# A change to a kernel

A Trainium2 kernel in raw Bass. Each change is traced through the code before it is run; then its result is given, and at the end why.

## The inputs

The reference program's inputs, by name, type and shape:

~~~text
x: float32 [4, 512, 512]
ctx_2048: float32 [4, 1024, 512]
mask_BxS2_bf1: bool [4, 1024]
L0_attn_wq_comp: float32 [512, 128]
L0_attn_wq_up: float32 [128, 2048]
L0_attn_wk: float32 [512, 128]
L0_attn_wv: float32 [512, 128]
L0_attn_q_norm_w: float32 [128]
L0_attn_k_norm_w: float32 [128]
L0_attn_sink_logit: float32 [16]
L0_attn_out_w1: float32 [4, 512, 512]
L0_attn_out_w2: float32 [2048, 512]
L0_xattn_Wq: float32 [512, 512]
L0_xattn_Wk: float32 [512, 128]
L0_xattn_Wv: float32 [512, 128]
L0_xattn_Wo: float32 [512, 512]
L0_ffn_w_gate: float32 [2048, 512]
L0_ffn_w_up: float32 [2048, 512]
L0_ffn_w_down: float32 [512, 2048]
~~~

## The kernel

This version passes the check below. Parts that the changes do not touch are left out, as marked.

~~~python
import concourse.bass as bass
from concourse import mybir
from contextlib import ExitStack
F32 = mybir.dt.float32
F32R = mybir.dt.float32r
BF16 = mybir.dt.bfloat16
U8 = mybir.dt.uint8
U32 = mybir.dt.uint32
ALU = mybir.AluOpType
ACT = mybir.ActivationFunctionType
AXX = mybir.AxisListType.X
P = 128
B, T, D = 4, 512, 512
DC = D // P
TILES = B * T // P
TPB = T // P
# ... lines 17 to 25 left out
F = 2048
FFN_CHUNKS = 24
MAGIC = 1.5 * 2.0 ** 23
# ... lines 29 to 37 left out
class CrossFetch:
    def __init__(self, nc, stack, shared, ctx_t, wq, wk, wv):
        def sem(name):
            return stack.enter_context(nc.semaphore("x_" + name))
# ... lines 42 to 61 left out
def decoder_layer(nc, ins, out):
# ... lines 63 to 66 left out
    with ExitStack() as stack:
        shared = stack.enter_context(nc.sbuf_tensor("shared", [P, 9216], F32))
        ident = stack.enter_context(nc.sbuf_tensor("ident", [P, P], F32))
        ident_bf = stack.enter_context(nc.sbuf_tensor("ident_bf", [P, P], BF16))
# ... lines 71 to 90 left out
def phase_self_attention(nc, x_rows, x1_rows, wq_comp, wq_up, wk, wv, q_norm_w, k_norm_w, sink,
                         w1t, w2, c_rope, c_window, c_ident, shared, w_mean, ident, ident_bf, rows, x1_stored, ffn_w, ffn_quant, ffn_total, fetch):
    with ExitStack() as stack:
        def sb(name, shape, dt=F32):
            return stack.enter_context(nc.sbuf_tensor("a_" + name, shape, dt))
        def ps(name, shape=(P, 512)):
            return stack.enter_context(nc.psum_tensor("a_" + name, list(shape), F32))
        sems = []
        def sem(name):
            sems.append(stack.enter_context(nc.semaphore("a_" + name)))
            return sems[-1]
# ... lines 102 to 186 left out
        stats_ready, mv_ready, var_ready, rstd_ready, bias_ready, h_ready = (
# ... lines 188 to 412 left out
        def _(dve):
# ... lines 414 to 423 left out
            for c in CS:
# ... lines 425 to 452 left out
                if t is not None:
# ... lines 454 to 456 left out
                    cols = slice(t % TPB * P, t % TPB * P + P)
# ... lines 458 to 493 left out
                if 0 <= c - 1 < STEPS:
# ... lines 495 to 498 left out
                    dve.tensor_tensor(out=pT_own[:, :].rearrange("p (a b) -> p a b", a=G1), in0=ps_pT[:, :].rearrange("p (a b) -> p a b", a=G1),
                                      in1=own_part, op=ALU.mult).then_inc(pT_own_ready, 1)
                    if len(blocks(k // 4)) == 2:
                        dve.tensor_tensor(out=pT_prev[:, :].rearrange("p (a b) -> p a b", a=G1), in0=ps_pT[:, :].rearrange("p (a b) -> p a b", a=G1),
                                          in1=prev_part, op=ALU.mult).then_inc(pT_prev_ready, 1)
                if 0 <= c + 2 < STEPS:
                    k = c + 2
                    dve.wait_ge(q_sq_ready, k + 1)
                    dve.tensor_reduce(out=q_ss[:, k % 2, :], in_=q_sq[:, :, :], axis=AXX, op=ALU.add).then_inc(q_ss_ready, 1)
                    dve.wait_ge(q_ss_ready, k + 1)
                    dve.tensor_scalar(q_ss[:, k % 2, :], q_ss[:, k % 2, :], P * EPS_RMS, None, ALU.add).then_inc(q_eps_ready, 1)
# ... lines 510 to 513 left out
                    if c in (8, 16, 24):
                        m = c // 8 - 1
                        dve.wait_ge(f_part_ready, 8 * m + 8)
                        dve.tensor_reduce(out=f_sum[:, m:m + 1], in_=f_part[:, 8 * m:8 * m + 8], axis=AXX, op=ALU.add).then_inc(f_sum_ready, 1)
                    if c in (14, 22, 30):
                        m = c // 8 - 1
                        dve.wait_ge(f_all_in, 16 * (m + 1))
                        dve.tensor_reduce(out=f_total[:, m:m + 1], in_=f_all[:, m, :], axis=AXX, op=ALU.add).then_inc(f_total_ready, 1)
# ... lines 522 to 530 left out
        def _(pool):
            pool.wait_ge(const_ready, 4)
            pool.wait_ge(const_in, 96)
            def rotate(x, tmp, n4, heads, mul_ready, count, rope_ready):
# ... lines 535 to 537 left out
                pool.tensor_tensor(out=tmp[:, :, 0, :], in0=x[:, :, 0:ROT], in1=cos, op=ALU.mult).then_inc(mul_ready, 1)
                pool.tensor_tensor(out=tmp[:, :, 1, 0:32], in0=x[:, :, 32:64], in1=nsin, op=ALU.mult).then_inc(mul_ready, 1)
                pool.tensor_tensor(out=tmp[:, :, 1, 32:64], in0=x[:, :, 0:32], in1=psin, op=ALU.mult).then_inc(mul_ready, 1)
                pool.wait_ge(mul_ready, count)
                pool.tensor_tensor(out=x[:, :, 0:ROT], in0=tmp[:, :, 0, :], in1=tmp[:, :, 1, :], op=ALU.add).then_inc(rope_ready, 1)
            for c in CS:
                t = tile_of(c, 9)
                if t is not None:
                    pool.wait_ge(var_ready, t + 1)
                    pool.tensor_tensor(out=ln_rstd[:, :], in0=ln_var[:, :], in1=half_neg[:, 0:1], op=ALU.pow).then_inc(rstd_ready, 1)
                if 0 <= c + 2 < STEPS:
# ... lines 549 to 552 left out
                    pool.tensor_tensor(out=q_sq[:, :, :], in0=q[:, k % 2], in1=q[:, k % 2], op=ALU.mult).then_inc(q_sq_ready, 1)
# ... lines 554 to 556 left out
                if t is not None:
# ... lines 558 to 562 left out
                    pool.tensor_tensor(out=qck[:, P:], in0=qck[:, P:], in1=qk_w[:, :], op=ALU.mult).then_inc(k_w_ready, 1)
                if 0 <= c < STEPS:
                    g = c % 4
                    pool.wait_ge(neg_max_ready, 4 * c + 4)
                    pool.tensor_tensor(out=sink_arg[:, c % 2, :], in0=neg_max[:, c % 2, :], in1=sinks[:, G1 * g:G1 * g + G1],
                                       op=ALU.add).then_inc(sink_arg_ready, 1)
# ... lines 569 to 573 left out
                    pool.tensor_tensor(out=p[:, c % 2, :, :], in0=p[:, c % 2, :, :],
                                       in1=inv_den[:, c % 2, :].unsqueeze(2).to_broadcast([P, G1, P]), op=ALU.mult).then_inc(p_ready, 1)
# ... lines 576 to 580 left out
        def _(pe):
# ... lines 582 to 600 left out
            for c in CS:
# ... lines 602 to 675 left out
                if 0 <= c + 3 < STEPS:
# ... lines 677 to 684 left out
                    cols = slice(g * 512, g * 512 + 512)
                    three(ps_up[:, :], qcT_hi[:, t % 2, :], qcT_lo[:, t % 2, :], up_hi[:, cols], up_lo[:, cols], True, True)\
# ... lines 687 to 711 left out
                if 0 <= c - 3 < STEPS:
# ... lines 713 to 717 left out
                    for j in range(G1):
                        hh, cols = G1 * g + j, slice(j * P, (j + 1) * P)
                        last = three(ps_out[:, :], aT_hi[:, k % 2, cols], aT_lo[:, k % 2, cols], w12_hi[:, hh, :], w12_lo[:, hh, :],
# ... lines 721 to 727 left out
MASKED = 2.0 ** 127
HEADS = B * HX
ROWS = 3 * DH
def phase_cross_attention(nc, x1_rows, x2_rows, ctx_t, mask, wo, c_slopes, c_slope_cols, c_key_rows, c_max_rows, shared, ident, rows, x1_stored,
                          x2_stored, fetch, ffn_quant, ffn_in, ffn_x, ffn_x_in, hq_first, first_max):
    with ExitStack() as stack:
        def sb(name, shape, dt=F32):
            return stack.enter_context(nc.sbuf_tensor("x_" + name, shape, dt))
        def ps(name, shape):
            return stack.enter_context(nc.psum_tensor("x_" + name, list(shape), F32))
        sems = []
        def sem(name):
            sems.append(stack.enter_context(nc.semaphore("x_" + name)))
            return sems[-1]
# ... lines 742 to 790 left out
        stats_ready, mv_ready, var_ready, rstd_ready, bias_ready, h_ready = (
            sem(n) for n in ("stats_ready", "mv_ready", "var_ready", "rstd_ready", "bias_ready", "h_ready"))
# ... lines 793 to 830 left out
        def jobs_until(name, part, batch):
            return finished.index((name, part, batch)) + 1
# ... lines 833 to 845 left out
        def _(sp):
# ... lines 847 to 895 left out
            for j in range(2):
                sp.wait_ge(x1_stored[j], 16 * (TILES // 2))
# ... lines 898 to 958 left out
        def _(act):
# ... lines 960 to 963 left out
            def normed(b, i):
                act.wait_ge(bias_ready, TPB * b + i + 1)
                act.activation(xt[:, i, :], xt[:, i, :], ACT.Identity, scale=ln_rstd[:, i:i + 1], bias=ln_bias[:, i:i + 1])\
                    .then_inc(h_ready, 1)
            def mask_to_row(b):
# ... lines 969 to 972 left out
                for j in range(2):
                    act.activation(mask_row[32 * j:32 * j + 1, :], mask_u8[32 * j:32 * j + 1, j * 512:(j + 1) * 512], ACT.Copy,
                                   scale=MASKED, bias=-MASKED).then_inc(mask_ready, 1)
            def evacuate(name, i, b):
# ... lines 977 to 982 left out
                if name == "Q":
                    if b and i == 0:
                        act.wait_ge(q_spread[3], queries_spread(3, b - 1))
                    elif b or i == 3:
                        act.wait_ge(q_spread[i - 1], queries_spread(i - 1, b))
                    act.activation(q_hi[:, :], ps_j[:, :], ACT.Copy, scale=QSCALE).then_inc(job_hi_ready, 1)
# ... lines 989 to 1005 left out
            for i in range(TPB):
                act.wait_ge(first_norm_made, i + 1)
                bank = (ps_a[:, 0, :], ps_a[:, 1, :], ps_o[0][:, :], ps_o[1][:, :])[i]
                act.activation(hT[:, :, i * P:(i + 1) * P], bank.rearrange("p (c n) -> p c n", c=DC), ACT.Copy)\
                    .then_inc(first_hT_ready, 1)
            def first_q_hi(i):
                act.wait_ge(first_q_made, i + 1)
                act.activation(q_stage(i, 0)[0], (ps_j[:, :], ps_x[:, :])[i], ACT.Copy, scale=QSCALE).then_inc(first_q_hi_ready, 1)
            act.wait_ge(first_q_made, 1)
            for j in range(2):
                act.activation(Q[0:DH, j, :], ps_j[j * DH:(j + 1) * DH, :], ACT.Copy, scale=QSCALE).then_inc(first_heads_hi_ready, 1)
# ... lines 1017 to 1023 left out
            for c, r in UNITS:
                v, b = 4 * c + r, c // HX
                work = 0 <= c < HEADS
                if work:
# ... lines 1028 to 1032 left out
                    act.activation(p[:, v % 3, :, :], ps_b[:, :, :], ACT.Exp, scale=any_valid[:, b % 2:b % 2 + 1]).then_inc(exp_ready, 1)
# ... lines 1034 to 1053 left out
                if (c, r) == (HEADS - 2, 3):
                    act.wait_ge(first_bias_ready, 1)
                    act.wait_ge(job_made, jobs_until("Q", 3, B - 1))
                    act.activation(first_row, ffn_x[0], ACT.Identity, scale=ln_rstd[:, 0:1], bias=ln_bias[:, 0:1]).then_inc(first_row_ready, 1)
                if (c, r) == (HEADS, 0):
                    act.wait_ge(first_max_ready, 3)
                    act.activation(first_row, first_row, ACT.Copy, scale=first_max[:, 2:3], bias=MAGIC).then_inc(first_round_ready, 1)
                if (c, r) == (HEADS, 1):
                    act.wait_ge(first_round_ready, 1)
                    act.activation(hq_first[:, :], first_row, ACT.Relu, scale=-1.0, bias=clip_bias[:, :])
                if work:
# ... lines 1065 to 1067 left out
                    elif r < 2:
# ... lines 1069 to 1071 left out
        def _(dve):
            dve.memset(half_neg[:, :], -0.5).then_inc(half_ready, 1)
            dve.memset(eps[:, :], EPS_LN).then_inc(half_ready, 1)
            dve.memset(clip_bias[:, :], MAGIC + QB - 1.0).then_inc(half_ready, 1)
# ... lines 1076 to 1081 left out
            def biases(b):
                dve.wait_ge(rstd_ready, b + 1)
                for i in range(TPB):
                    dve.tensor_scalar(ln_bias[:, i:i + 1], mv[:, i, 0:1], ln_rstd[:, i:i + 1], -1.0, ALU.mult, ALU.mult)\
                        .then_inc(bias_ready, 1)
            def first_mask_to_row():
                dve.wait_ge(mask_in, 16)
                for j in range(2):
                    dve.tensor_scalar(mask_row[32 * j:32 * j + 1, :], mask_u8[32 * j:32 * j + 1, j * 512:(j + 1) * 512],
                                       MASKED, MASKED, ALU.mult, ALU.subtract).then_inc(mask_ready, 1)
# ... lines 1092 to 1094 left out
            def evacuate(name, i, b):
                done = jobs_until(name, i, b)
                dve.wait_ge(job_made, done)
                if name == "K":
                    dve.wait_ge(job_hi_ready, highs_until[(name, i, b)])
                    cols = slice(i * 512, (i + 1) * 512)
                    dve.tensor_tensor(out=k_lo[:, cols], in0=ps_j[:, :], in1=k_hi[:, cols].bitcast(F32), op=ALU.subtract)\
                        .then_inc(job_read, 1)
                if name == "Q":
                    dve.wait_ge(job_hi_ready, highs_until[(name, i, b)])
                    dve.scalar_tensor_tensor(out=q_lo[:, :], in0=ps_j[:, :], scalar=QSCALE, in1=q_hi[:, :].bitcast(F32),
                                             op0=ALU.mult, op1=ALU.subtract).then_inc(job_read, 1)
                if name == "V":
                    dve.wait_ge(job_hi_ready, highs_until[(name, i, b)])
                    at = V[:, b % 2, 4 * i:4 * i + 4, :, :]
                    dve.tensor_tensor(out=at[:, :, :, DH:2 * DH],
                                      in0=ps_j[:, :].rearrange("p (t g d) -> p t g d", g=GX, d=DH),
                                      in1=at[:, :, :, 0:DH].bitcast(F32), op=ALU.subtract).then_inc(job_read, 1)
                if name == "out":
                    residual(ps_j, TPB * b + i)
            def residual(bank, k):
                dve.wait_ge(res_in[k % 3], 16 * (k // 3 + 1))
                dve.tensor_tensor(out=x1t[:, k % 3, :], in0=bank[:, :], in1=x1t[:, k % 3, :], op=ALU.add).then_inc(job_read, 1)
            def last_residual(bank, i):
# ... lines 1119 to 1123 left out
                dve.tensor_tensor(out=last_rows(i), in0=bank, in1=last_rows(i), op=ALU.add).then_inc(job_read, 1)
# ... lines 1125 to 1135 left out
            def numerator(k):
                j, G = k % HPG, k // HPG
                dve.wait_ge(o_copied, k + 1)
                dve.tensor_tensor(out=num[j * DH:(j + 1) * DH, G % 2, :], in0=ps_o[k % 2][0:DH, :], in1=pv_lo, op=ALU.add)\
                    .then_inc(num_ready, 1)
            def inverse(G, k):
                if k == 0:
                    dve.wait_ge(den_copied, HPG * (G + 1))
                part = den[:, G % 2, k * P:(k + 1) * P]
                dve.reciprocal(part, part).then_inc(inv_ready, 1)
# ... lines 1146 to 1150 left out
            def first_k(i):
                dve.wait_ge(first_k_made, i + 1)
                dve.wait_ge(first_k_hi_ready, i + 1)
                cols = slice(i * 512, (i + 1) * 512)
                dve.tensor_tensor(out=k_lo[:, cols], in0=ps_b[:, i, :], in1=k_hi[:, cols].bitcast(F32), op=ALU.subtract)\
# ... lines 1156 to 1169 left out
            def first_q_lo(i):
                hi, lo = q_stage(i, 0)
                dve.wait_ge(first_q_hi_ready, i + 1)
                dve.scalar_tensor_tensor(out=lo, in0=(ps_j[:, :], ps_x[:, :])[i], scalar=QSCALE, in1=hi.bitcast(F32),
                                         op0=ALU.mult, op1=ALU.subtract).then_inc(first_q_ready, 1)
            dve.wait_ge(first_q_made, 1)
            for j in range(2):
                dve.wait_ge(first_heads_hi_ready, j + 1)
                dve.scalar_tensor_tensor(out=Q[2 * DH:3 * DH, j, :], in0=ps_j[j * DH:(j + 1) * DH, :], scalar=QSCALE,
                                         in1=Q[0:DH, j, :].bitcast(F32), op0=ALU.mult, op1=ALU.subtract).then_inc(first_heads_lo_ready, 1)
            first_q_lo(0)
            for c, r in UNITS:
# ... lines 1182 to 1198 left out
                if r == 2 and 0 <= c + 1 < HEADS:
                    dve.wait_ge(max_made, c + 2)
                    dve.tensor_tensor(out=Q[ROWS:ROWS + 7, (c + 1) % HX, :].rearrange("a (j n) -> a j n", j=TPB),
                                      in0=ps_x[0:7, 0:P].unsqueeze(1).to_broadcast([7, TPB, P]),
                                      in1=max_places.rearrange("a (j n) -> a j n", j=TPB), op=ALU.mult).then_inc(max_row_ready, 1)
# ... lines 1204 to 1209 left out
                if c == HEADS - 1 and r >= 2:
# ... lines 1211 to 1213 left out
                    dve.tensor_tensor(out=p_lo[:, v % 3, blocks], in0=p[:, v % 3, blocks], in1=p_hi[:, r, blocks].bitcast(F32), op=ALU.subtract)\
                        .then_inc(last_lo_ready, 1)
                if (c, r) == (HEADS - 4, 3):
                    dve.wait_ge(ffn_x_in[0], 16)
                    dve.wait_ge(h_ready, TPB * B)
                    dve.wait_ge(var_ready, B)
# ... lines 1220 to 1222 left out
                if (c, r) == (HEADS - 2, 0):
                    dve.wait_ge(first_rstd_ready, 1)
                    dve.tensor_scalar(ln_bias[:, 0:1], mv[:, 0, 0:1], ln_rstd[:, 0:1], -1.0, ALU.mult, ALU.mult).then_inc(first_bias_ready, 1)
                if (c, r) == (HEADS - 1, 2):
# ... lines 1227 to 1230 left out
                    dve.tensor_scalar(first_max[:, 1:2], first_max[:, 0:1], EPS_Q, 1.0 / QB, ALU.max, ALU.mult).then_inc(first_max_ready, 1)
# ... lines 1232 to 1249 left out
        def _(pool):
            def deviations(b):
                pool.wait_ge(mv_ready, TPB * (b + 1))
                pool.tensor_tensor(out=ln_var[:, :], in0=mv[:, :, 1], in1=eps[:, :], op=ALU.add).then_inc(var_ready, 1)
                pool.wait_ge(var_ready, b + 1)
                pool.tensor_tensor(out=ln_rstd[:, :], in0=ln_var[:, :], in1=half_neg[:, :], op=ALU.pow).then_inc(rstd_ready, 1)
            def normalise(G):
# ... lines 1257 to 1260 left out
                pool.tensor_tensor(out=aT[:, G % (GX + 1), :], in0=num[:, G % 2, :], in1=den[:, G % 2, :], op=ALU.mult).then_inc(aT_ready, 1)
# ... lines 1262 to 1271 left out
            for c, r in UNITS:
                v, b, hh = 4 * c + r, c // HX, c % HX
                if 0 <= c < HEADS and v != 4 * HEADS - 2:
# ... lines 1275 to 1280 left out
                    pool.tensor_tensor(out=p_lo[:, v % 3, blocks], in0=p[:, v % 3, blocks], in1=p_hi[:, r, blocks].bitcast(F32), op=ALU.subtract)\
# ... lines 1282 to 1286 left out
                if (c, r) == (HEADS - 3, 1):
                    pool.wait_ge(first_mv_ready, 1)
                    pool.tensor_tensor(out=ln_var[:, 0:1], in0=mv[:, 0, 1:2], in1=eps[:, 0:1], op=ALU.add).then_inc(first_var_ready, 1)
# ... lines 1290 to 1293 left out
            G = HEADS // HPG - 1
            pool.wait_ge(num_ready, HEADS)
            pool.wait_ge(job_made, jobs_until("out", 3, (G - GX - 1) // GX))
            for k in range(TPB):
                cols = slice(k * P, (k + 1) * P)
                pool.wait_ge(inv_ready, 4 * G + k + 1)
                pool.tensor_tensor(out=aT[:, G % (GX + 1), cols], in0=num[:, G % 2, cols], in1=den[:, G % 2, cols], op=ALU.mult).then_inc(aT_ready, 1)
        @block.tensor
        def _(pe):
# ... lines 1303 to 1328 left out
            for i in range(TPB):
                bank = (ps_a[:, 0, :], ps_a[:, 1, :], ps_o[0][:, :], ps_o[1][:, :])[i]
                pe.wait_ge(h_ready, i + 1)
                for a in range(DC):
                    last = pe.transpose(bank[:, a * P:(a + 1) * P], xt[:, i, a * P:(a + 1) * P], ident[:, :])
# ... lines 1334 to 1345 left out
            for c, r in UNITS:
# ... lines 1347 to 1395 left out
                if 0 <= w < 4 * HEADS:
# ... lines 1397 to 1406 left out
                    bank = ps_o[kw % 2]
                    if w < 4 * HEADS - 2:
                        pe.wait_ge(lo_ready, w + 1)
                    elif w == 4 * HEADS - 2:
# ... lines 1411 to 1414 left out
                    for j in range(2):
                        vs = V[:, bw % 2, 2 * rw + j, gw, :]
                        pe.matmul(bank[0:ROWS, :], vs, p_hi[:, rw, j], start=(rw == 0 and j == 0), stop=False)
                        last = pe.matmul(bank[0:ROWS, :], vs, p_lo[:, w % 3, j], start=False, stop=(rw == 3 and j == 1))
# ... lines 1419 to 1430 left out
                for k, i in last_out.get((c, r), ()):
                    G = GX * (B - 1) + k
# ... lines 1433 to 1451 left out
            G = HEADS // HPG - 1
# ... lines 1453 to 1456 left out
QB = 128.0
HB = 256
XR = 8
NQ = TILES * 4
def phase_feed_forward(nc, x2_rows, out_rows, c_had, shared, ident, ident_bf, x2_stored, w_mean, ffn_quant, ffn_in, ffn_x, ffn_x_in, hq_first, first_max):
    with ExitStack() as stack:
        def sb(name, shape, dt=F32):
            return stack.enter_context(nc.sbuf_tensor("f_" + name, shape, dt))
        def ps(name, shape, dt=F32):
            return stack.enter_context(nc.psum_tensor("f_" + name, list(shape), dt))
        sems = []
        def sem(name):
            sems.append(stack.enter_context(nc.semaphore("f_" + name)))
            return sems[-1]
# ... lines 1471 to 1473 left out
        wg = shared[:, 0:4096].bitcast(BF16).rearrange("p (c n) -> p c n", c=DC)
        wu = shared[:, 4096:8192].bitcast(BF16).rearrange("p (c n) -> p c n", c=DC)
# ... lines 1476 to 1490 left out
        gate_scale = sb("gate_scale", [P, 2])
        up_scale = sb("up_scale", [P, 4, 2])
        hqT = sb("hqT", [P, 2, DC, P], BF16)
        gate = sb("gate", [P, 2, 512])
# ... lines 1495 to 1497 left out
        zr = sb("zr", [P, 2, F])
# ... lines 1499 to 1502 left out
        z_max = sb("z_max", [P, 4])
        z_deq = sb("z_deq", [P, 4])
        zq = sb("zq", [P, F], BF16)
        zqT = sb("zqT", [P, 2, 8, P], BF16)
        ps_g = ps("ps_g", (P, 512))
        ps_u = ps("ps_u", (P, 512))
        ps_t = [ps(f"ps_t{k}", (P, 512)) for k in range(2)]
# ... lines 1510 to 1515 stand in the diff
        const_ready, had_ready = sem("const_ready"), sem("had_ready")
        stats_ready, mv_ready, var_ready, rstd_ready, ln_bias_ready, h_ready, h_max_ready = (
            sem(n) for n in ("stats_ready", "mv_ready", "var_ready", "rstd_ready", "ln_bias_ready", "h_ready",
                             "h_max_ready"))
        hr_ready, hq_ready, hqT_made, hqT_ready, scale_ready = (
            sem(n) for n in ("hr_ready", "hq_ready", "hqT_made", "hqT_ready", "scale_ready"))
        gate_ready, up_ready, silu_ready, f_ready, fC_ready, fA_ready, fB_ready = (
            sem(n) for n in ("gate_ready", "up_ready", "silu_ready", "f_ready", "fC_ready", "fA_ready", "fB_ready"))
        fT_made, fT_hi_ready, fT_lo_ready, z_made, zr_ready, z_half_ready, z_max_ready = (
            sem(n) for n in ("fT_made", "fT_hi_ready", "fT_lo_ready", "z_made", "zr_ready", "z_half_ready",
# ... lines 1526 to 1535 stand in the diff
                eng.wait_ge(fA_ready, 4 * n + q)
            a = f[:, n % 2, q * 512:(q + 2) * 512].rearrange("p (u s n) -> p u s n", u=2, s=2)
            o = fC[:, :].rearrange("p (u s n) -> p u s n", u=2, s=2)
            eng.tensor_tensor(out=o[:, :, 0, :], in0=a[:, :, 0, :], in1=a[:, :, 1, :], op=ALU.add).then_inc(fC_ready, 1)
            eng.tensor_tensor(out=o[:, :, 1, :], in0=a[:, :, 0, :], in1=a[:, :, 1, :], op=ALU.subtract).then_inc(fC_ready, 1)
# ... lines 1541 to 1543 left out
            eng.tensor_tensor(out=fA[:, q * 512:(q + 1) * 512], in0=fC[:, 0:512], in1=fC[:, 512:], op=ALU.add).then_inc(fA_ready, 1)
            eng.tensor_tensor(out=fA[:, (q + 1) * 512:(q + 2) * 512], in0=fC[:, 0:512], in1=fC[:, 512:], op=ALU.subtract)\
                .then_inc(fA_ready, 1)
        def between_halves(eng, n, half):
# ... lines 1548 to 1550 left out
            eng.tensor_tensor(out=fB[:, n % 3, half * 1024:(half + 1) * 1024], in0=fA[:, 0:1024], in1=fA[:, 1024:],
                               op=ALU.subtract if half else ALU.add).then_inc(fB_ready, 1)
# ... lines 1553 to 1555 left out
        def _(sp):
# ... lines 1557 to 1559 left out
            for n in range(TILES):
                sp.wait_ge(out_ready, n + 1)
                sp.dma_start(out_rows[n * P:(n + 1) * P, :], y_out[:, n % 2, :]).then_inc(stored[n % 2], 16)
                if n + XR < TILES:
# ... lines 1564 to 1566 left out
            for j in range(2):
                sp.wait_ge(stored[j], 16 * (TILES // 2))
        @block.scalar
        def _(act):
            act.dma_start(had_raw[:, :, :], c_had.rearrange("p (a n) -> p a n", a=2)).then_inc(had_in, 16)
            act.wait_ge(const_ready, 2)
            act.activation(warm[:, :], half_neg[:, :], ACT.Silu)
            def quantise(m, half):
                part = zr[:, m % 2, half * 1024:(half + 1) * 1024]
                act.activation(part, part, ACT.Copy, scale=z_max[:, 3:4], bias=MAGIC).then_inc(z_round_ready, 1)
                act.wait_ge(z_round_ready, 2 * m + half + 1)
                if m >= 1:
                    act.wait_ge(zqT_made, 2 * (m - 1) + half + 1)
                act.activation(zq[:, half * 1024:(half + 1) * 1024], part, ACT.Relu, scale=-1.0, bias=clip_bias[:, :])\
                    .then_inc(zq_ready, 1)
            for c in steps:
                i, n = c % 4, c // 4
                if c == 5:
                    act.wait_ge(had_in, 16)
                    act.activation(had[:, :, :], had_raw[:, :, :], ACT.Copy).then_inc(had_ready, 1)
                if quarter(c, 10):
                    act.wait_ge(fT_made, c - 9)
                    if quarter(c, 12):
# ... lines 1590 to 1596 stand in the diff
                        act.wait_ge(down_ready, 4 * (m - 1) + 2)
                    act.activation(zqT[:, 0], ps_q[:, :, :], ACT.Copy, bias=1.0 - QB).then_inc(zqT_ready, 1)
                if quarter(c, 0):
                    act.wait_ge(gate_ready, c + 1)
# ... lines 1601 to 1616 stand in the diff
                    act.activation(hr[:, :], h[:, :], ACT.Copy, scale=h_max[:, 2:3], bias=MAGIC).then_inc(hr_ready, 1)
                    act.wait_ge(hr_ready, m)
# ... lines 1619 to 1625 stand in the diff
                    act.wait_ge(z_made, c - 10)
                    if m >= 2:
                        act.wait_ge(zq_ready, 2 * (m - 1))
                    act.activation(zr[:, m % 2, j * 512:(j + 1) * 512], ps_z[c % 2][:, :], ACT.Copy).then_inc(zr_ready, 1)
                if i == 3 and quarter(c, 15):
                    m = (c - 15) // 4
                    act.wait_ge(zr_ready, 4 * (m + 1))
                    act.wait_ge(z_max_ready, 4 * (m + 1))
                    quantise(m, 0)
        @block.vector
# ... lines 1636 to 1643 stand in the diff
                    if m >= 2:
                        dve.wait_ge(stored[m % 2], 16 * (m // 2))
                    dve.scalar_tensor_tensor(out=y_out[:, m % 2, :], in0=ps_d[:, :], scalar=z_deq[:, m % 4:m % 4 + 1],
                                             in1=xt[m % XR], op0=ALU.mult, op1=ALU.add).then_inc(out_ready, 1)
                if i == 0 and n in range(TILES):
                    if n >= 2:
                        dve.wait_ge(silu_ready, 4 * (n - 1))
                    row_max = h_max[:, 1:2] if n else first_max[:, 1:2]
                    dve.tensor_scalar(gate_scale[:, n % 2:n % 2 + 1], row_max, w_mean[:, 0:1], None, ALU.mult)\
                        .then_inc(scale_ready, 1)
                    dve.tensor_scalar(up_scale[:, n % 4, 0:1], row_max, w_mean[:, 1:2], F ** -0.5, ALU.mult, ALU.mult)\
                        .then_inc(scale_ready, 1)
                    dve.wait_ge(scale_ready, 3 * n + 2)
                    dve.tensor_scalar(up_scale[:, n % 4, 1:2], up_scale[:, n % 4, 0:1], QB, None, ALU.mult)\
                        .then_inc(scale_ready, 1)
                if i == 1 and quarter(c, 13) or i == 3 and quarter(c, 15):
                    m, half = (c - 13) // 4, i // 2
                    dve.wait_ge(zr_ready, 4 * m + 2 * half + 2)
                    dve.tensor_reduce(out=z_half[:, half:half + 1], in_=zr[:, m % 2, half * 1024:(half + 1) * 1024], axis=AXX,
                                      op=ALU.max, apply_absolute_value=True).then_inc(z_half_ready, 1)
                    if half:
                        dve.wait_ge(z_half_ready, 2 * m + 2)
                        dve.tensor_scalar(z_max[:, 0:1], z_half[:, 0:1], z_half[:, 1:2], up_scale[:, m % 4, 0:1], ALU.max, ALU.mult)\
                            .then_inc(z_max_ready, 1)
                        dve.wait_ge(z_max_ready, 4 * m + 1)
                        dve.tensor_scalar(z_max[:, 1:2], z_max[:, 0:1], EPS_Q, None, ALU.max).then_inc(z_max_ready, 1)
                        dve.wait_ge(z_max_ready, 4 * m + 2)
                        dve.reciprocal(z_max[:, 2:3], z_max[:, 1:2]).then_inc(z_max_ready, 1)
                        dve.wait_ge(z_max_ready, 4 * m + 3)
                        if m >= 1:
                            dve.wait_ge(z_round_ready, 2 * m)
# ... lines 1675 to 1680 stand in the diff
                    between_halves(dve, n - 1, 0)
                    between_halves(dve, n - 1, 1)
                if i == 2 and quarter(c, 18):
                    m = (c - 18) // 4
# ... lines 1685 to 1702 stand in the diff
                        .then_inc(h_max_ready, 1)
                    dve.wait_ge(h_max_ready, 3 * m - 2)
                    dve.tensor_scalar(h_max[:, 1:2], h_max[:, 0:1], EPS_Q, 1.0 / QB, ALU.max, ALU.mult).then_inc(h_max_ready, 1)
                    dve.wait_ge(h_max_ready, 3 * m - 1)
                    dve.reciprocal(h_max[:, 2:3], h_max[:, 1:2]).then_inc(h_max_ready, 1)
                if i == 3 and 0 <= n + 1 < TILES:
                    m = n + 1
                    dve.wait_ge(hqT_made, m + 1)
# ... lines 1711 to 1717 stand in the diff
                    dve.wait_ge(stats_ready, m)
                    dve.bn_aggr(out=mv[:, :], in_=stats[:, :]).then_inc(mv_ready, 1)
                    dve.wait_ge(mv_ready, m)
                    dve.tensor_scalar(ln_var[:, :], mv[:, 1:2], EPS_LN, None, ALU.add).then_inc(var_ready, 1)
                if quarter(c, 0):
                    dve.wait_ge(up_ready, c + 1)
# ... lines 1724 to 1738 stand in the diff
                if i == 1 and quarter(c, 5) and n - 1 not in VECTOR_TILES:
                    between_halves(pool, n - 1, 0)
                    between_halves(pool, n - 1, 1)
                if i == 2 and quarter(c, 2):
                    between_quarters(pool, n, 0)
        @block.tensor
        def _(pe):
            for c in steps:
                i, n = c % 4, c // 4
                if c == 0:
                    pe.wait_ge(ffn_in[0], 16)
                    pe.wait_ge(ffn_in[1], 16)
                if quarter(c, 10):
                    m, j = quarter(c, 10)
# ... lines 1753 to 1758 stand in the diff
                    last.then_inc(fT_made, 1)
                if i == 3 and 0 <= n + 1 < TILES:
                    m = n + 1
                    if m:
                        pe.wait_ge(hq_ready, m)
                    if m >= 5:
                        pe.wait_ge(zqT_ready, 2 * (m - 4))
                    for a in range(DC):
                        last = pe.transpose(ps_q[:, a, :], (hq if m else hq_first)[:, a * P:(a + 1) * P], ident_bf[:, :])
                    last.then_inc(hqT_made, 1)
# ... lines 1769 to 1783 stand in the diff
                    pe.wait_ge(fT_lo_ready, k + 1)
                    if k == 0:
# ... lines 1786 to 1791 stand in the diff
                                last = pe.matmul(ps_z[c % 2][:, s * HB:(s + 1) * HB], part[:, (c - 1) % 2, 2 * s + a, :], had[:, a, :],
                                                 start=(part is fT_hi and a == 0), stop=(part is fT_lo and a == 1))
                    last.then_inc(z_made, 1)
                if i == 0 and quarter(c, 16) or i == 1 and quarter(c, 17):
                    m = n - 4
# ... lines 1797 to 1806 stand in the diff
                    pe.wait_ge(zqT_ready, 2 * m + j // 2 + 1)
                    if m == 0 and j == 0:
                        pe.wait_ge(ffn_in[2], 16)
                    if j == 0 and m >= 1:
                        pe.wait_ge(out_ready, m)
                    for a in range(4):
                        last = pe.matmul(ps_d[:, :], zqT[:, j // 2, 4 * (j % 2) + a, :], wd[:, 4 * j + a, :],
                                         start=(j == 0 and a == 0), stop=(j == 3 and a == 3))
                    last.then_inc(down_ready, 1)
# ... lines 1816 to 1827 left out
    last = np.arange(S, dtype=f) - (S - 1)
# ... lines 1829 to 1853 left out
~~~

## The check

Each version is built for the chip and then run in the instruction-level simulator with its race detector on. The run must end, and the outputs must be finite and agree with the reference within bounds. A version can fail by a data race, a semaphore race, a deadlock, NaN or inf, wrong values, a read of memory that it has not written, or a refusal by the build. The simulator fills memory that was never written with NaN and refuses most reads of bytes that still belong to an earlier tile. The race detector takes semaphore waits and drains, with what follows from them, as order. Queue order serves between TensorE's matmuls and transposes, except in the row-tile case below; on another engine it does not order a compute instruction's write after an earlier compute instruction's read, whatever the distance. It also counts as data races, when nothing orders them, two engines on one PSUM bank and 32-partition quadrant, reads included; two matmuls from different row tiles of one tiling mode into one bank and quadrant; and two Pool instructions in which different Q7 cores both read or both write the same 16 partitions, the cores being counted from each operand's start partition. A wait on an engine's compute instruction covers its earlier compute instructions. Most reads of SBUF or PSUM bytes last written under another tensor's name are refused, padding included.

## Change 1, to the kernel above

~~~diff
--- before.py
+++ after.py
@@ -1510,6 +1510,7 @@
         ps_z = [ps(f"ps_z{k}", (P, 512)) for k in range(2)]
         ps_q = ps("ps_q", (P, 8, P), BF16)
         ps_d = ps("ps_d", (P, 512))
+        ps_last = ps_g[:, :].bitcast(BF16).rearrange("p (a n) -> p a n", a=8)
         had_in = sem("had_in")
         x_in = ffn_x_in + [sem(f"x_in{j}") for j in range(2, XR)]
         stored = [sem(f"stored{j}") for j in range(2)]
@@ -1526,10 +1527,17 @@
                              "z_max_ready"))
         z_round_ready, zq_ready, zqT_made, zqT_ready, down_ready, out_ready = (
             sem(n) for n in ("z_round_ready", "zq_ready", "zqT_made", "zqT_ready", "down_ready", "out_ready"))
-        steps = range(-1, NQ + 22)
+        FILL = 10
+        steps = range(-2, NQ + 22)
+        def gate_bank(c):
+            return ps_t[c % 2] if c < FILL else ps_g
+        def up_bank(c):
+            return ps_z[c % 2] if c < FILL else ps_u
         def quarter(c, lag):
             return divmod(c - lag, 4) if 0 <= c - lag < NQ else None
         VECTOR_TILES = (0, TILES - 1)
+        LAST = TILES - 4
+        VECTOR_HALVES = (TILES - 1,)
         def between_quarters(eng, n, q):
             eng.wait_ge(f_ready, 4 * n + q + 2)
             if n or q:
@@ -1590,7 +1598,7 @@
                         act.wait_ge(z_made, c - 11)
                     act.activation(fT_hi[:, c % 2], ps_t[c % 2][:, :].rearrange("p (a n) -> p a n", a=4), ACT.Copy)\
                         .then_inc(fT_hi_ready, 1)
-                if i == 1 and quarter(c, 17):
+                if i == 1 and quarter(c, 17) and (c - 17) // 4 < LAST:
                     m = (c - 17) // 4
                     act.wait_ge(zqT_made, 2 * m + 1)
                     if m >= 1:
@@ -1601,16 +1609,16 @@
                     act.wait_ge(scale_ready, 3 * (n + 1))
                     if c >= 2:
                         act.wait_ge(f_ready, c - 1)
-                    act.activation(gate[:, c % 2, :], ps_g[:, :], ACT.Silu, scale=gate_scale[:, n % 2:n % 2 + 1])\
+                    act.activation(gate[:, c % 2, :], gate_bank(c)[:, :], ACT.Silu, scale=gate_scale[:, n % 2:n % 2 + 1])\
                         .then_inc(silu_ready, 1)
-                if i == 1 and 1 <= n + 1 < TILES:
+                if i == 0 and 1 <= n + 1 < TILES:
                     m = n + 1
                     act.wait_ge(ln_bias_ready, m)
                     if m >= 2:
                         act.wait_ge(h_max_ready, 3 * (m - 1))
                     act.activation(h[:, :], xt[m % XR], ACT.Identity, scale=ln_rstd[:, :], bias=ln_bias[:, :])\
                         .then_inc(h_ready, 1)
-                if i == 2 and 1 <= n + 1 < TILES:
+                if i == 1 and 1 <= n + 1 < TILES:
                     m = n + 1
                     act.wait_ge(h_max_ready, 3 * m)
                     act.wait_ge(h_ready, m)
@@ -1619,7 +1627,7 @@
                     if m >= 2:
                         act.wait_ge(hqT_made, m)
                     act.activation(hq[:, :], hr[:, :], ACT.Relu, scale=-1.0, bias=clip_bias[:, :]).then_inc(hq_ready, 1)
-                if i == 0 and quarter(c, 16):
+                if i == 0 and quarter(c, 16) and (c - 16) // 4 not in VECTOR_HALVES:
                     quantise((c - 16) // 4, 1)
                 if quarter(c, 11):
                     m, j = quarter(c, 11)
@@ -1636,8 +1644,20 @@
         def _(dve):
             dve.memset(half_neg[:, :], -0.5).then_inc(const_ready, 1)
             dve.memset(clip_bias[:, :], MAGIC + QB - 1.0).then_inc(const_ready, 1)
+            def quantise(m):
+                part = zr[:, m % 2, 1024:2048]
+                dve.wait_ge(z_max_ready, 4 * (m + 1))
+                dve.tensor_scalar(part, part, z_max[:, 3:4], MAGIC, ALU.mult, ALU.add).then_inc(z_round_ready, 1)
+                dve.wait_ge(z_round_ready, 2 * m + 2)
+                dve.wait_ge(zqT_made, 2 * m)
+                dve.tensor_scalar(zq[:, 1024:2048], part, MAGIC + QB - 1.0, 0.0, ALU.subtract, ALU.min).then_inc(zq_ready, 1)
             for c in steps:
                 i, n = c % 4, c // 4
+                if i == 1 and quarter(c, 17) and (c - 17) // 4 >= LAST:
+                    m = (c - 17) // 4
+                    dve.wait_ge(zqT_made, 2 * m + 1)
+                    dve.wait_ge(down_ready, 4 * (m - 1) + 2)
+                    dve.tensor_scalar(zqT[:, 0], ps_q[:, :, :], 1.0 - QB, None, ALU.add).then_inc(zqT_ready, 1)
                 if i == 1 and quarter(c, 21):
                     m = (c - 21) // 4
                     dve.wait_ge(down_ready, 4 * (m + 1))
@@ -1675,6 +1695,8 @@
                         dve.tensor_scalar(z_max[:, 3:4], z_max[:, 2:3], up_scale[:, m % 4, 1:2], None, ALU.mult)\
                             .then_inc(z_max_ready, 1)
                         dve.tensor_scalar(z_deq[:, m % 4:m % 4 + 1], z_max[:, 1:2], w_mean[:, 2:3], 1.0 / QB, ALU.mult, ALU.mult)
+                if i == 0 and quarter(c, 16) and (c - 16) // 4 in VECTOR_HALVES:
+                    quantise((c - 16) // 4)
                 if i == 0 and quarter(c, 4) and n - 1 in VECTOR_TILES:
                     between_quarters(dve, n - 1, 2)
                 if i == 1 and quarter(c, 5) and n - 1 in VECTOR_TILES:
@@ -1685,18 +1707,22 @@
                     dve.wait_ge(zqT_made, 2 * m + 2)
                     if m >= 1:
                         dve.wait_ge(down_ready, 4 * m)
-                    dve.tensor_scalar(zqT[:, 1], ps_q[:, :, :], 1.0 - QB, None, ALU.add).then_inc(zqT_ready, 1)
+                    if m in VECTOR_HALVES:
+                        dve.tensor_scalar(zqT[:, 1], ps_last, -1.0, 1.0 - QB, ALU.mult, ALU.add).then_inc(zqT_ready, 1)
+                    else:
+                        dve.tensor_scalar(zqT[:, 1], ps_last if m >= LAST else ps_q[:, :, :], 1.0 - QB, None, ALU.add)\
+                            .then_inc(zqT_ready, 1)
                 if quarter(c, 10):
                     dve.wait_ge(fT_hi_ready, c - 9)
                     if quarter(c, 12):
                         dve.wait_ge(z_made, c - 11)
                     dve.tensor_tensor(out=fT_lo[:, c % 2], in0=ps_t[c % 2][:, :].rearrange("p (a n) -> p a n", a=4),
                                       in1=fT_hi[:, c % 2].bitcast(F32), op=ALU.subtract).then_inc(fT_lo_ready, 1)
-                if i == 1 and 1 <= n + 1 < TILES:
+                if i == 0 and 1 <= n + 1 < TILES:
                     m = n + 1
                     dve.wait_ge(rstd_ready, m)
                     dve.tensor_scalar(ln_bias[:, :], mv[:, 0:1], ln_rstd[:, :], -1.0, ALU.mult, ALU.mult).then_inc(ln_bias_ready, 1)
-                if i == 2 and 1 <= n + 1 < TILES:
+                if i == 1 and 1 <= n + 1 < TILES:
                     m = n + 1
                     dve.wait_ge(h_ready, m)
                     dve.tensor_reduce(out=h_max[:, 0:1], in_=h[:, :], axis=AXX, op=ALU.max, apply_absolute_value=True)\
@@ -1711,7 +1737,7 @@
                     if m >= 2:
                         dve.wait_ge(up_ready, 4 * (m - 1))
                     dve.tensor_scalar(hqT[:, m % 2], ps_q[:, 0:DC, :], 1.0 - QB, None, ALU.add).then_inc(hqT_ready, 1)
-                if i == 3 and n + 2 < TILES:
+                if i == 2 and n + 2 < TILES:
                     m = n + 2
                     dve.wait_ge(x_in[m % XR], 16 * (m // XR + 1))
                     dve.bn_stats(out=stats[:, :], in_=xt[m % XR]).then_inc(stats_ready, 1)
@@ -1724,15 +1750,15 @@
                     dve.wait_ge(silu_ready, c + 1)
                     if n >= 2:
                         dve.wait_ge(fC_ready, 4 * (n - 2) + 2 * (i // 2) + 2)
-                    dve.tensor_tensor(out=f[:, n % 2, i * 512:(i + 1) * 512], in0=ps_u[:, :], in1=gate[:, c % 2, :], op=ALU.mult)\
+                    dve.tensor_tensor(out=f[:, n % 2, i * 512:(i + 1) * 512], in0=up_bank(c)[:, :], in1=gate[:, c % 2, :], op=ALU.mult)\
                         .then_inc(f_ready, 1)
         @block.gpsimd
         def _(pool):
             pool.wait_ge(const_ready, 2)
             for c in steps:
                 i, n = c % 4, c // 4
-                if i == 0 and 1 <= n + 1 < TILES:
-                    pool.wait_ge(var_ready, n + 1)
+                if i == 3 and n + 2 < TILES:
+                    pool.wait_ge(var_ready, n + 2)
                     pool.tensor_tensor(out=ln_rstd[:, :], in0=ln_var[:, :], in1=half_neg[:, :], op=ALU.pow).then_inc(rstd_ready, 1)
                 if i == 0 and quarter(c, 4) and n - 1 not in VECTOR_TILES:
                     between_quarters(pool, n - 1, 2)
@@ -1753,6 +1779,8 @@
                     pe.wait_ge(fB_ready, 2 * m + j // 2 + 1)
                     if quarter(c, 12):
                         pe.wait_ge(fT_lo_ready, c - 11)
+                    if c < FILL + 2:
+                        pe.wait_ge(silu_ready, c - 1)
                     for a in range(4):
                         last = pe.transpose(ps_t[c % 2][:, a * P:(a + 1) * P], fB[:, m % 3, (4 * j + a) * P:(4 * j + a + 1) * P],
                                             ident[:, :])
@@ -1769,15 +1797,19 @@
                 if quarter(c, 0):
                     pe.wait_ge(hqT_ready, n + 1)
                     cols = slice(i * 512, (i + 1) * 512)
-                    if c >= 1:
+                    if c >= FILL:
                         pe.wait_ge(silu_ready, c)
+                    elif c >= 2:
+                        pe.wait_ge(silu_ready, c - 1)
                     for k in range(DC):
-                        last = pe.matmul(ps_g[:, :], hqT[:, n % 2, k, :], wg[:, k, cols], start=(k == 0), stop=(k == DC - 1))
+                        last = pe.matmul(gate_bank(c)[:, :], hqT[:, n % 2, k, :], wg[:, k, cols], start=(k == 0), stop=(k == DC - 1))
                     last.then_inc(gate_ready, 1)
-                    if c >= 1:
+                    if c >= FILL:
                         pe.wait_ge(f_ready, c)
+                    elif c >= 2:
+                        pe.wait_ge(f_ready, c - 1)
                     for k in range(DC):
-                        last = pe.matmul(ps_u[:, :], hqT[:, n % 2, k, :], wu[:, k, cols], start=(k == 0), stop=(k == DC - 1))
+                        last = pe.matmul(up_bank(c)[:, :], hqT[:, n % 2, k, :], wu[:, k, cols], start=(k == 0), stop=(k == DC - 1))
                     last.then_inc(up_ready, 1)
                 if quarter(c, 11):
                     k = c - 11
@@ -1786,6 +1818,8 @@
                         pe.wait_ge(had_ready, 1)
                     if k >= 2:
                         pe.wait_ge(zr_ready, k - 1)
+                    else:
+                        pe.wait_ge(f_ready, FILL)
                     for s in range(2):
                         for part in (fT_hi, fT_lo):
                             for a in range(2):
@@ -1797,10 +1831,13 @@
                     pe.wait_ge(zq_ready, 2 * m + i + 1)
                     if i == 0:
                         pe.wait_ge(hqT_ready, min(n + 1, TILES))
+                    elif m < LAST:
+                        pe.wait_ge(zqT_ready, 2 * m + 1)
                     else:
-                        pe.wait_ge(zqT_ready, 2 * m + 1)
+                        pe.wait_ge(silu_ready, NQ)
+                    bank = ps_last if i and m >= LAST else ps_q
                     for a in range(8):
-                        last = pe.transpose(ps_q[:, a, :], zq[:, (8 * i + a) * P:(8 * i + a + 1) * P], ident_bf[:, :])
+                        last = pe.transpose(bank[:, a, :], zq[:, (8 * i + a) * P:(8 * i + a + 1) * P], ident_bf[:, :])
                     last.then_inc(zqT_made, 1)
                 if quarter(c, 17):
                     m, j = quarter(c, 17)
~~~

### Trace

1. The hunks in order.
 - `ps_last`: bf16 view `[P, 8, 128]` of `ps_g`, 2 KiB, one bank.
 - `steps` starts at -2. `FILL = 10`. `gate_bank`/`up_bank` choose `ps_t`/`ps_z` for c < 10. `LAST = 12`, `VECTOR_HALVES = (15,)`, with TILES = 16 and NQ = 64.
 - Scalar: the `zqT[:, 0]` copy only for m < 12; Silu reads `gate_bank(c)`; `h` moves to i == 0 and `hr`/`hq` to i == 1; `quantise(m, 1)` is skipped for m = 15.
 - Vector: a new `quantise`, using `z_round_ready`, `zqT_made` and `zq_ready`; `zqT[:, 0]` for m >= 12; `zqT[:, 1]` from `ps_last` for m >= 12, sign turned for m = 15; `ln_bias`, `h_max` and `bn_stats` each one step earlier; `f` reads `up_bank(c)`.
 - Pool: the `pow` moves to i == 3, with `var_ready >= n + 2`.
 - Tensor: changed waits on `silu_ready`/`f_ready` and a new bank for the second-half transposes.

2. `ps_last`. Is the operand legal? 512 fp32 viewed as 1024 bf16, eight blocks of 128, is one bank, the shape of `ps_q`. The Trainium skill's PSUM page says transposes write the input dtype, and that unit-step aligned pairs land at their own addresses. VectorE reads PSUM in any dtype. The name stays that of `ps_g`. Legal.

3. The earlier LayerNorm chain. c = -2 has i = 2, n = -1, so `bn_stats` runs for m = 1; c = -1 has i = 3, and Pool waits `var_ready >= 1`. At c = 0 `ln_bias` waits `rstd_ready >= 1`, and Scalar's `h` waits `ln_bias_ready >= 1`. At c = 1 the reduce waits `h_ready >= 1` and `hr` waits `h_max_ready >= 3`. In the middle, n = 5: `mv` for m = 7 is written at i == 2, after `h_ready >= 6` at i == 1, which follows the reads of `ln_bias` and `ln_rstd`. Pool rewrites `ln_rstd` only after `var_ready >= 7`, itself after that wait. Last trip: `n + 2 < 16` ends at n = 13, m = 15, read at n = 14. Does the earlier `h_max[:, 1:2]` overwrite the value that the scales still read? The scales at i == 0 are covered by `dve.wait_ge(scale_ready, 3 * n + 2)`. This chain closes.

4. The fill banks. At c = 2 the gate matmul into `ps_t[0]` waits `silu_ready >= 1`, so Silu 0 has read it; the up matmul into `ps_z[0]` waits `f_ready >= 1`. At c = 9 both waits are 8, covering step 7. At c = 10 the transposes into `ps_t[0]` wait `silu_ready >= 9`, covering step 8; at c = 11, `>= 10`, covering step 9. The first `ps_z` matmul, c = 11, waits `f_ready >= FILL`, all ten. `ps_g` at c = 10 is fresh. Each bank is read under the name it was written by. Closed.

5. The late `ps_last` transposes. m = 12, i = 1 is c = 65, after the last gate matmul at c = 63, and `pe.wait_ge(silu_ready, NQ)` covers its read. For m = 13 does anything cover Vector's read of `ps_last` for m = 12? The `down` matmul j = 2 at c = 67 waits `zqT_ready >= 2 * 12 + 2`, which stands earlier in TensorE's queue than c = 69. For `ps_q` at i = 0, m = 13, j = 0 at c = 65 waited `zqT_ready >= 25`. `zqT[:, 0]` is guarded by `down_ready >= 4 * (m - 1) + 2`. Closed.

6. The arithmetic of m = 15. Scalar makes `Relu(MAGIC + 127 - x)` = 127 - q, clipped, and adding -127 gives -q. Vector makes min(x - (MAGIC + 127), 0) = q - 127; times -1, plus -127, is -q. The values are at most 255 in magnitude, exact in bf16. Agreement.

7. The semaphores of m = 15. Before, both halves were issued by Scalar, so `z_round_ready` and `zq_ready` rose in half order. Now half 0 is Scalar's, at c = 75:
`act.activation(part, part, ACT.Copy, scale=z_max[:, 3:4], bias=MAGIC).then_inc(z_round_ready, 1)`
`act.wait_ge(z_round_ready, 2 * m + half + 1)`, that is, 31. Half 1 is Vector's, at c = 76:
`dve.tensor_scalar(part, part, z_max[:, 3:4], MAGIC, ALU.mult, ALU.add).then_inc(z_round_ready, 1)`, then a wait for 32.
After m = 14 the count is 30. Does anything put Scalar's increment before Vector's? Vector's instruction is preceded by `z_max_ready >= 64`, which is Vector's own last reduction chain; Scalar's is released by the same count. Vector's earlier wait in that chain, `z_round_ready >= 2 * m`, is only 30. Between c = 75's chain and `quantise` on Vector stand no other active blocks: lag 10 and lag 0 ended at c = 73 and 63, and `h_max`, `hqT` and `bn_stats` have ended too. So the two increments are unordered, and either takes the count from 30 to 31.

8. Consequence on Scalar. Vector's increment alone can satisfy the wait for 31, so the Relu can read half 0 without the completion of Scalar's own rounding being established. That is a wait that two different increments can meet.

9. `zq_ready` next. It stands at 30. Scalar's Relu of half 0 and Vector's `min` of half 1 each add one; TensorE at c = 76 waits `zq_ready >= 2 * 15 + 0 + 1` = 31. Vector's path requires `z_round_ready >= 32`, which implies Scalar's rounding, but not its Relu. Its other wait, `dve.wait_ge(zqT_made, 2 * m)` = 30, concerns tile 14. So Vector's `zq_ready` increment may reach 31 first, and TensorE would transpose `zq[:, 0:1024]` before Scalar's write is known finished. The same fault again.

10. Deadlock. Scalar needs 31, Vector 32, TensorE 31 then 32; all increments come without a cycle. `zqT_ready` changes producer only between m = 11 and 12, and Vector's first increment for m = 12 follows `zqT_made >= 25`, whose transposes follow TensorE's wait for 24 at c = 63. That count is ordered.

11. Weighing. The bank moves and the schedule shift close. The split of tile 15's quantisation between two engines leaves `z_round_ready` and `zq_ready` shared by unordered increments whose intermediate value 31 is waited on. This ambiguity is present whatever the timing; the data races are what follows from it. The forecast is a semaphore race, met at c = 75 to 76.

Verdict before the run: it fails with a semaphore race (chance of passing: 5 in 100).

### Result

The version failed with a semaphore race.

~~~text
SemaphoreRace: Activation (I-18480) waits for semaphore $150 f_z_round_ready >= 31, which can be met by DVE (I-19600) (incremented it to 31) and also by Activation (I-18478) (incremented it to 32): on hardware the wait may pass after either.
~~~

## Trying a fix

Step 7 found this: Scalar's wait for `z_round_ready` 31 is met by Vector's increment or by its own, then counted 32. Step 9's twin on `zq_ready` remains. The repair must order each Vector increment after Scalar's; waiting for `2 * m + 1` before each does so.

~~~diff
--- before.py
+++ after.py
@@ -1648,7 +1648,9 @@
                 part = zr[:, m % 2, 1024:2048]
                 dve.wait_ge(z_max_ready, 4 * (m + 1))
+                dve.wait_ge(z_round_ready, 2 * m + 1)
                 dve.tensor_scalar(part, part, z_max[:, 3:4], MAGIC, ALU.mult, ALU.add).then_inc(z_round_ready, 1)
                 dve.wait_ge(z_round_ready, 2 * m + 2)
                 dve.wait_ge(zqT_made, 2 * m)
+                dve.wait_ge(zq_ready, 2 * m + 1)
                 dve.tensor_scalar(zq[:, 1024:2048], part, MAGIC + QB - 1.0, 0.0, ALU.subtract, ALU.min).then_inc(zq_ready, 1)
             for c in steps:
~~~

Vector now adds to 32 only after Scalar's 31 on both semaphores, so neither wait for 31 can be met by Vector. Scalar's half 0 needs only `z_max_ready` 64, `zr_ready` 64 and `zqT_made` 29, none of which comes after Vector's new waits, so no cycle forms. Totals stay 32. The Vector work of tile 15 overlaps less with Scalar's. The remaining risk is a second fault in the bank moves or the shifted chain, which the first one hid. Chance of passing: 88 in 100.

The patched version passed the check.

The run confirms that, with both waits, the check finds no race, deadlock or wrong value in the simulator; the patched version was not run on a chip. Neither wait was tested alone. The fault is cured, but with more order than the data need: Vector's rounding of half 1 now follows Scalar's rounding of half 0, and Vector's `min` follows Scalar's Relu, though they touch other columns. That gives up part of the overlap of the two halves: Vector's rounding may still run beside Scalar's Relu. The forecast's "must" is too strong, because by the rule below separate semaphores for Vector's half, with TensorE's second-half wait moved to them, would also remove the ambiguity. The forecast's "needs only" omits Scalar's own `z_round_ready` wait for 31.

## Why change 1 failed

The rule, which comes from the check and the message, concerns an increment that a wait did not count. It is safe when it is ordered after that wait, or after the increments that the wait counted; it races only when it is ordered after neither. Here Vector's increment was ordered after neither Scalar's wait for 31 nor Scalar's own increment. Before the change Scalar issued both halves in order and waited for its own rounding of half 0 before it started half 1.

A chip can be harmed. By the code, Vector's `zq_ready` increment could release TensorE before Scalar's Relu has written `zq[:, 0:1024]`, and the Trainium skill's architecture page calls unsynchronised concurrent access a real hazard. Not run on a chip.

The trace in hindsight. The forecast before the first run was right, by the true cause: step 7 found the pair of increments and the count.

Step 10 is false in "`zqT_ready` changes producer only between m = 11 and 12". For m up to 11 Scalar raises it for `zqT[:, 0]` and Vector for `zqT[:, 1]`, so the producer alternates within every tile; from m = 12 Vector raises both. Its order at the switch recounts correctly: 24 is waited for at c = 63, before the transposes that bring `zqT_made` to 25.

Step 9's second fault, on `zq_ready`, is in no message. By the code it stands without the second wait, but no run showed it alone. The patched version's pass also speaks, for the check, for the bank moves and the schedule shift that steps 3 to 5 closed, since it leaves them as the change made them.

To carry over. When part of a loop's work moves to another engine but keeps incrementing the same semaphore, check for each intermediate count that is waited on whether every increment which that count does not include is ordered after the wait, or after the increments that it does include.
